# A change to a kernel

A Trainium2 kernel in Tile for eight cores. Each change is traced through the code before it is run; then its result is given, and at the end why.

## The inputs

From the reference program:

~~~python
kernel_name = 'mk_seq_postln_d1_jaxref_r8_2254fb'
~~~

The reference program's inputs, by name, type and shape, before any split over the cores:

~~~text
L0_attn_x: bfloat16 [2, 1024, 128]
L0_attn_in_w: bfloat16 [128, 512]
L0_attn_conv_w: bfloat16 [256, 1, 4]
L0_attn_conv_b: bfloat16 [256]
L0_attn_x_proj_w: bfloat16 [256, 96]
L0_attn_dt_w: bfloat16 [64, 256]
L0_attn_dt_b: bfloat16 [256]
L0_attn_A_log: bfloat16 [256, 16]
L0_attn_D: bfloat16 [256]
L0_attn_out_w: bfloat16 [256, 128]
L0_attn_norm_w: bfloat16 [128]
L0_ffn_centroids: bfloat16 [8, 128]
L0_ffn_ln_g: bfloat16 [8, 128]
L0_ffn_ln_b: bfloat16 [8, 128]
L0_ffn_w1: bfloat16 [8, 128, 512]
L0_ffn_b1: bfloat16 [8, 512]
L0_ffn_w2: bfloat16 [8, 512, 128]
L0_ffn_b2: bfloat16 [8, 128]
~~~

## The kernel

This version passes the check below.

~~~python
import math
import concourse.bass as bass
from concourse import mybir
AF = mybir.ActivationFunctionType
ALU = mybir.AluOpType
GROUP = [list(range(8))]
EPS = 1e-5
NEG = -1e30
def input_shard_spec():
    return {
        "L0_attn_x": ("core_a", None, None),
        "L0_attn_dt_w": (None, "core_b"),
        "L0_attn_dt_b": ("core_b",),
        "L0_attn_A_log": ("core_b", "hbm"),
        "L0_attn_D": ("core_b",),
    }
def kernel(tc, ins, outs):
    nc = tc.nc
    ctx = []
    def enter(cm):
        v = cm.__enter__()
        ctx.append(cm)
        return v
    try:
        body(tc, nc, ins, outs, enter)
    finally:
        for cm in reversed(ctx):
            cm.__exit__(None, None, None)
def body(tc, nc, ins, outs, enter):
    bf, fh, f32 = mybir.dt.bfloat16, mybir.dt.float16, mybir.dt.float32
    I = lambda n: ins["L0_attn_" + n]
    F = lambda n: ins["L0_ffn_" + n]
    out = outs[0]
    V, G, S, T = nc.vector, nc.gpsimd, nc.scalar, nc.tensor
    cst = enter(tc.sbuf_pool(name="cst", bufs=1))
    wk = enter(tc.sbuf_pool(name="wk", bufs=2))
    pA = enter(tc.psum_pool(name="pA", bufs=4))
    pB = enter(tc.psum_pool(name="pB", bufs=2))
    pY = enter(tc.psum_pool(name="pY", bufs=1))
    pO = enter(tc.psum_pool(name="pO", bufs=1))
    dr = enter(tc.tile_pool(name="dr", bufs=1, space=bass.MemoryType.DRAM))
    def C(name, shape, dt=f32):
        return cst.tile(shape, dt, name=name)
    def PA(shape=(128, 512), dt=f32):
        return pA.tile(list(shape), dt, name="a", tag="a")
    xq = C("xq", [128, 8, 128], bf)
    yr = [C(f"yr{c}", [128, 8, 64], bf) for c in range(2)]
    ev = [C(f"ev{c}", [128, 8, 128], bf) for c in range(2)]
    cc = enter(tc.collective(replica_groups=GROUP, shared_outs=[xq[:], yr[0][:], yr[1][:], ev[0][:], ev[1][:]], sems=5))
    enter(tc.manual_schedule())
    def a2a(dst, src, sem):
        i = cc.remote_dma_broadcast_einops(dst[:], src, remote_sem=cc.sems[sem], rearrange="R p S f -> S p R f")
        cc.wait_inc(cc.sems[sem], i, acquire=[dst[:]])
    xr = [C(f"xr{c}", [128, 4, 128], bf) for c in range(2)]
    xsrc = I("x")[0].rearrange("(c p a) d -> c p a d", c=2, a=4)
    win = C("win", [128, 512], bf)
    cvb = C("cvb", [128, 256, 4], bf)
    nw = C("nw", [128, 1], bf)
    cb = C("cb", [128, 2], bf)
    xpw = C("xpw", [128, 2, 96], bf)
    dtw = C("dtw", [64, 128], bf)
    dtb = C("dtb", [1, 128], bf)
    alog = C("alog", [128, 8], bf)
    xs = C("xs", [128, 8, 128], bf)
    outw = C("outw", [128, 2, 128], bf)
    w1 = C("w1", [128, 8, 512], bf)
    w2 = C("w2", [128, 8, 4, 128], bf)
    glc = C("glc", [24, 128], bf)
    b1x = C("b1x", [33, 512], bf)
    b2 = C("b2", [8, 128], bf)
    Dv = C("Dv", [128, 1], bf)
    ld = nc.sync.dma_start
    ld(out=xr[0][:], in_=xsrc[0])
    ld(out=win[:], in_=I("in_w")[:, :])
    ld(out=cvb[:].rearrange("p d k -> p (d k)"), in_=I("conv_w")[:, :, :].rearrange("d o k -> o (d k)").to_broadcast([128, 1024]))
    S.dma_start(out=nw[:], in_=I("norm_w")[:].unsqueeze(1))
    ld(out=xpw[:], in_=I("x_proj_w")[:, :].rearrange("(k p) j -> p k j", k=2))
    ld(out=dtw[:], in_=I("dt_w")[:, :])
    ld(out=xr[1][:], in_=xsrc[1])
    ld(out=cb[:], in_=I("conv_b")[:].rearrange("(k p) -> p k", k=2))
    ld(out=dtb[:], in_=I("dt_b")[:].unsqueeze(0))
    ld(out=alog[:], in_=I("A_log")[:, :])
    ld(out=glc[16:24, :], in_=F("centroids")[:, :])
    ld(out=w1[:], in_=F("w1")[:, :, :].rearrange("e d f -> d e f"))
    ld(out=outw[:], in_=I("out_w")[:, :].rearrange("(h p) d -> p h d", h=2))
    ld(out=Dv[:], in_=I("D")[:].unsqueeze(1))
    ld(out=xs[:].rearrange("p s d -> p (s d)"), in_=I("x")[0].rearrange("(p s) d -> p (s d)", s=8))
    ld(out=b2[:], in_=F("b2")[:, :])
    ld(out=w2[:].rearrange("p e k d -> p e (k d)"), in_=F("w2")[:, :, :].rearrange("e (p k) d -> p e (k d)", k=4))
    S.preload_act_table_set("silu_and_others")
    zz = C("zz", [128, 512], bf)
    V.memset(zz[:], 0.0)
    id32 = C("id32", [128, 128], f32)
    G.memset(id32[:], 0.0)
    G.affine_select(out=id32[:], in_=id32[:], compare_op=ALU.not_equal, fill=1.0, base=0,
                    pattern=[[-1, 128]], channel_multiplier=1)
    ones = C("ones", [1, 512], fh)
    pw = C("pw", [128, 4], f32)
    hT = C("hT", [128, 1027], fh)
    kc = C("kc", [128, 4], f32)
    V.memset(pw[:], -0.5)
    V.memset(hT[:, 0:3], 0.0)
    V.memset(kc[:, 0:1], EPS * EPS)
    V.memset(kc[:, 1:2], EPS)
    V.memset(kc[:, 2:3], math.log(2.0))
    V.memset(kc[:, 3:4], 1.0)
    idb = C("idb", [128, 128], bf)
    idh = C("idh", [128, 128], fh)
    rhx = C("rhx", [128, 144], bf)
    V.tensor_copy(idh[:], id32[:])
    V.tensor_copy(idb[:], id32[:])
    def fill(n, pool=None):
        w = PA()
        for i in range(n):
            T.matmul(w[:], lhsT=zz[:, 0:128], rhs=zz[:], start=True, stop=True)
    V.memset(b1x[:], 0.0)
    fill(4)
    dve_pid = V.partition_id()
    dhV, nhV = (dve_pid // 2) % 2, dve_pid % 2
    sp_pid = nc.sync.partition_id()
    nhS = sp_pid % 2
    wc = C("wc", [128, 4, 256], fh)
    cb32 = C("cb32", [128, 2])
    nw32 = C("nw32", [128, 1])
    wres = C("wres", [128, 128], fh)
    Dd = C("Dd", [128, 128], fh)
    An = C("An", [128, 8])
    u = C("u", [128, 2, 1024], fh)
    uf = u[:].rearrange("p k t -> p (k t)")
    sres = C("sres", [128, 2, 512], f32)
    BT = C("BT", [128, 8, 8], fh)
    duT = C("duT", [128, 8, 128], fh)
    dlt = C("dlt", [128, 1024], f32)
    st = [C(f"st{n}", [128, 1024], bf) for n in range(8)]
    Cbc = [C(f"Cbc{c}", [128, 8, 512], fh) for c in range(2)]
    fr = [dict() for _ in range(2)]
    def stats(c):
        ssq = wk.tile([128, 4], f32, name="ssq")
        junk = wk.tile([128, 2, 128], f32, name="junk")
        junk2 = wk.tile([128, 2, 128], f32, name="junk2")
        for a in range(2):
            S.activation(junk[:, a, :], xr[c][:, a, :], AF.Square, accum_out=ssq[:, a:a + 1])
        for a in range(2, 4):
            V.scalar_tensor_tensor(out=junk2[:, a - 2, :], in0=xr[c][:, a, :], scalar=1.0, in1=xr[c][:, a, :],
                                   op0=ALU.mult, op1=ALU.mult, accum_out=ssq[:, a:a + 1])
        fr[c]["ssq"] = ssq
    def rfac(c):
        ssq = fr[c]["ssq"]
        ms = wk.tile([128, 4], f32, name="ms")
        G.tensor_scalar(out=ms[:], in0=ssq[:], scalar1=1.0 / 128, scalar2=EPS, op0=ALU.mult, op1=ALU.add)
        rr = wk.tile([128, 4], fh, name="rr")
        G.tensor_tensor(out=rr[:], in0=ms[:], in1=pw[:], op=ALU.pow)
        fr[c]["rr"] = rr
    def trans(c):
        tp = PA((128, 4, 128), bf)
        for a in range(4):
            T.transpose(tp[:, a, :], xr[c][:, a, :], idb[:])
        xt = wk.tile([128, 4, 128], fh, name="xt")
        S.copy(xt[:], tp[:])
        fr[c]["xt"] = xt
    def rbc(c):
        rb = PA((128, 4, 128))
        for a in range(4):
            T.matmul(rb[:, a, :], lhsT=fr[c]["rr"][:, a:a + 1].to_broadcast([128, 128]), rhs=idh[:], start=True, stop=True)
        V.tensor_tensor(out=hT[:, 3 + c * 512:3 + (c + 1) * 512].rearrange("d (p a) -> d a p", a=4),
                        in0=fr[c]["xt"][:], in1=rb[:], op=ALU.mult)
    def conv_mm(c, m, ks):
        if ks[0] == 0:
            fr[c]["up", m] = PA()
        up = fr[c]["up", m]
        for k in ks:
            T.matmul(up[:], lhsT=wc[:, k, m * 128:(m + 1) * 128], rhs=hT[:, c * 512 + k:c * 512 + k + 512],
                     start=(k == 0), stop=(k == 3))
    def conv_act(c, m):
        S.activation(u[:, m, c * 512:(c + 1) * 512], fr[c]["up", m][:], AF.Silu, bias=cb32[:, m:m + 1])
    def conv(c, m):
        conv_mm(c, m, range(4))
        conv_act(c, m)
    def res_mm(c):
        rp = PA()
        T.matmul(rp[:], lhsT=wres[:], rhs=hT[:, 3 + c * 512:3 + (c + 1) * 512], start=True, stop=True)
        fr[c]["rp"] = rp
    def res_act(c):
        S.activation(sres[:, c, :], fr[c]["rp"][:], AF.Silu)
    pj = [dict() for _ in range(2)]
    wdt = C("wdt", [128, 2, 128], fh)
    def prep_dt():
        xpt = PA((64, 2, 128), bf)
        for k in range(2):
            T.transpose(xpt[:, k, :], xpw[:, k, 0:64], idb[:])
        xT = C("xpT", [64, 2, 128], bf)
        S.copy(xT[:], xpt[:])
        fr[0]["xpT"] = xT
    def prep_wdt():
        xT = fr[0]["xpT"]
        wp = PA((128, 2, 128))
        for k in range(2):
            T.matmul(wp[:, k, :], lhsT=xT[:, k, :], rhs=dtw[:], start=True, stop=True)
        V.tensor_copy(wdt[:], wp[:])
    def proj_b(c):
        pb = PA((128, 4, 16))
        for t in range(4):
            for k in range(2):
                T.matmul(pb[:, t, :], lhsT=u[:, k, c * 512 + t * 128:c * 512 + (t + 1) * 128], rhs=xpw[:, k, 64:80],
                         start=(k == 0), stop=(k == 1))
        V.tensor_copy(BT[:, 4 * c:4 * c + 4, :], pb[:, :, bass.ds(nhV * 8, 8)])
    def proj_c(c, eng):
        sl = slice(c * 512, (c + 1) * 512)
        pc = PA((16, 512))
        for k in range(2):
            T.matmul(pc[:], lhsT=xpw[:, k, 80:96], rhs=u[:, k, sl], start=(k == 0), stop=(k == 1))
        cs = wk.tile([16, 512], fh, name="cs")
        if eng is V:
            V.tensor_copy(cs[:], pc[:])
        else:
            S.copy(cs[:], pc[:])
        scr = dr.tile([16, 512], fh, name=f"scr{c}")
        nc.sync.dma_start(out=scr[:], in_=cs[:])
        for hf in range(2):
            nc.sync.dma_start(out=Cbc[c][:, 4 * hf:4 * hf + 4, :],
                              in_=scr[bass.ds(nhS * 8 + 4 * hf, 4), :].unsqueeze(0).to_broadcast([128, 4, 512]))
    def proj_x(c, eng):
        px = PA()
        T.matmul(px[:], lhsT=dtb[:], rhs=ones[:], start=True, stop=False)
        for k in range(2):
            T.matmul(px[:], lhsT=wdt[:, k, :], rhs=u[:, k, c * 512:(c + 1) * 512], start=False, stop=(k == 1))
        ab = wk.tile([128, 512], f32, name="ab")
        if eng is V:
            V.tensor_scalar(out=ab[:].bitcast(mybir.dt.uint32), in0=px[:].bitcast(mybir.dt.uint32), scalar1=0x7FFFFFFF, scalar2=None, op0=ALU.bitwise_and)
        else:
            S.activation(ab[:], px[:], AF.Abs)
        pj[c]["px"], pj[c]["ab"] = px, ab
    def splus(c):
        px, ab = pj[c]["px"], pj[c]["ab"]
        ex = wk.tile([128, 512], f32, name="ex")
        S.activation(ex[:], ab[:], AF.Exp, scale=-1.0)
        ln = wk.tile([128, 512], f32, name="ln")
        S.activation(ln[:], ex[:], AF.Ln, bias=1.0)
        pj[c]["px"], pj[c]["ln"] = px, ln
    def delta(c):
        sl = slice(c * 512, (c + 1) * 512)
        V.scalar_tensor_tensor(out=dlt[:, sl], in0=pj[c]["px"][:], scalar=0.0, in1=pj[c]["ln"][:], op0=ALU.max, op1=ALU.add)
        du = wk.tile([128, 512], fh, name="du")
        V.tensor_tensor(out=du[:], in0=dlt[:, sl], in1=uo[:, sl], op=ALU.mult)
        pj[c]["du"] = du
    def dutr(c):
        du = pj[c]["du"]
        pt = PA((128, 4, 128), fh)
        for t in range(4):
            T.transpose(pt[:, t, :], du[:, t * 128:(t + 1) * 128], idh[:])
        V.tensor_copy(duT[:, 4 * c:4 * c + 4, :], pt[:])
    uo = C("uo", [128, 1024], fh)
    def uown(c):
        V.tensor_copy(uo[:, c * 512:(c + 1) * 512], uf[:, bass.ds(dhV * 1024 + c * 512, 512)])
    dgs = {}
    def diag(c, n):
        d = wk.tile([128, 4, 128], fh, name="dg", bufs=8)
        G.affine_select(out=d[:], in_=BT[:, 4 * c:4 * c + 4, n].unsqueeze(2).to_broadcast([128, 4, 128]),
                        compare_op=ALU.is_equal, fill=0.0, base=0, pattern=[[0, 4], [-1, 128]], channel_multiplier=1)
        dgs[c, n] = d
    dAs, bds = {}, {}
    def expA(c, n):
        d = wk.tile([128, 512], f32, name="dA", bufs=9)
        S.activation(d[:], dlt[:, c * 512:(c + 1) * 512], AF.Exp, scale=An[:, n:n + 1])
        dAs[c, n] = d
    def bdm(c, n):
        bd = pB.tile([128, 512], f32, name="bd")
        for t in range(4):
            T.matmul(bd[:, t * 128:(t + 1) * 128], lhsT=duT[:, 4 * c + t, :], rhs=dgs[c, n][:, t, :], start=True, stop=True)
        bds[c, n] = bd
    def scan(c, n):
        V.tensor_tensor_scan(out=st[n][:, c * 512:(c + 1) * 512], data0=dAs[c, n][:], data1=bds[c, n][:],
                             initial=(0.0 if c == 0 else st[n][:, 511:512]), op0=ALU.mult, op1=ALU.add)
    ys = [None, None]
    def cmul(c, n, eng):
        sc = wk.tile([128, 512], bf, name="sc", bufs=6)
        eng.tensor_tensor(out=sc[:], in0=st[n][:, c * 512:(c + 1) * 512], in1=Cbc[c][:, n, :], op=ALU.mult)
        scs[c, n] = sc
    def ymm(c, n):
        if n == 0:
            ys[c] = pY.tile([128, 512], f32, name="y")
        T.matmul(ys[c][:], lhsT=idb[:], rhs=scs.pop((c, n))[:], start=(n == 0), stop=(n == 7))
    scs = {}
    def ymd(c):
        T.matmul(ys[c][:], lhsT=Dd[:], rhs=uo[:, c * 512:(c + 1) * 512], start=False, stop=False)
    def gate(c):
        yg = wk.tile([128, 8, 64], bf, name="yg")
        V.tensor_tensor(out=yg[:], in0=ys[c][:].rearrange("d (j s) -> d s j", s=8),
                        in1=sres[:, c, :].rearrange("d (j s) -> d s j", s=8), op=ALU.mult)
        a2a(yr[c], yg[:], 1 + c)
    MB = C("MB", [128, 2, 512], bf)
    glT = C("glT", [128, 24])
    iot = C("iot", [128, 8], mybir.dt.uint32)
    LM = C("LM", [128, 8, 128], bf)
    CE = C("CE", [33, 8, 32], bf)
    ohs = [C(f"oh{c}", [128, 4, 32], bf) for c in range(2)]
    owx = C("owx", [128, 2, 144], bf)
    xqT = C("xqT", [128, 2, 128], bf)
    avg = C("avg", [128, 128], f32)
    def consts_late():
        G.iota(iot[:], pattern=[[1, 8]], base=0, channel_multiplier=0)
        G.memset(CE[0:32], 1.0)
        G.affine_select(out=CE[0:32], in_=CE[0:32], compare_op=ALU.is_equal, fill=0.0, base=0,
                        pattern=[[-1, 8], [1, 32]], channel_multiplier=0)
        G.affine_select(out=CE[0:32], in_=CE[0:32], compare_op=ALU.is_equal, fill=0.0, base=0,
                        pattern=[[0, 8], [-1, 32]], channel_multiplier=1)
        G.memset(CE[32:33], NEG)
        G.affine_select(out=CE[32:33], in_=CE[32:33], compare_op=ALU.not_equal, fill=0.0, base=0,
                        pattern=[[-1, 8], [1, 32]], channel_multiplier=0)
        for o in ohs:
            G.memset(o[:], 0.0)
        G.memset(avg[:], 1.0 / 128)
    def loads_pool():
        G.dma_start(out=glc[0:8, :], in_=F("ln_g")[:, :])
        G.dma_start(out=glc[8:16, :], in_=F("ln_b")[:, :])
        G.dma_start(out=b1x[0:8, :], in_=F("b1")[:, :])
    def prep_gl():
        gp = PA((128, 24), bf)
        T.transpose(gp[:], glc[:], idb[0:24, 0:24])
        V.tensor_copy(glT[:], gp[:])
    def lmask():
        lf = LM[:].rearrange("p e c -> p (e c)")
        for g in range(2):
            V.tensor_copy(lf[:, 516 * g:516 * g + 484:161], glT[:, 8 + 4 * g:12 + 4 * g])
    def mb_mm(g, js):
        if js[0] < 0:
            pj[0]["mb", g] = PA()
        mp = pj[0]["mb", g]
        for j in js:
            if j < 0:
                T.matmul(mp[:], lhsT=CE[:, 4 * g:4 * g + 4, :], rhs=b1x[:], start=True, stop=False)
            else:
                T.matmul(mp[:], lhsT=LM[:, 4 * g + j, :], rhs=w1[:, 4 * g + j, :], start=False, stop=(j == 3))
    def mb_act(g, eng):
        (V.tensor_copy if eng is V else S.copy)(MB[:, g, :], pj[0]["mb", g][:])
    pa = {}
    def prep_aff1():
        mp = PA((128, 8))
        T.matmul(mp[:], lhsT=avg[:], rhs=glT[:, 16:24], start=True, stop=True)
        ot = PA((128, 2, 128), bf)
        for h in range(2):
            T.transpose(ot[:, h, :], outw[:, h, :], idb[:])
        pa["mp"], pa["ot"] = mp, ot
    def prep_affv():
        c2 = C("c2", [128, 8])
        V.tensor_tensor(out=c2[:], in0=glT[:, 16:24], in1=pa["mp"][:], op=ALU.subtract)
        pa["c2"] = c2
    def prep_affo():
        oT = C("oT", [128, 2, 128])
        S.copy(oT[:], pa["ot"][:])
        pa["oT"] = oT
        G.tensor_scalar(out=rhx[:, 0:128], in0=id32[:], scalar1=2.0, scalar2=1.0, op0=ALU.mult, op1=ALU.mult)
        G.tensor_copy(owx[:, :, 0:128], outw[:])
    def prep_aff2():
        oc = PA((128, 2, 8))
        for h in range(2):
            T.matmul(oc[:, h, :], lhsT=pa["oT"][:, h, :], rhs=pa["c2"][:], start=True, stop=True)
        pa["oc"] = oc
    def prep_aff3():
        c2, oc = pa["c2"], pa["oc"]
        V.tensor_copy(owx[:, :, 128:136], oc[:])
        V.tensor_scalar(out=rhx[:, 128:136], in0=c2[:], scalar1=2.0, scalar2=None, op0=ALU.mult)
        V.scalar_tensor_tensor(out=rhx[:, 136:144], in0=c2[:], scalar=2.0, in1=rhx[:, 128:136], op0=ALU.mult, op1=ALU.subtract)
        V.tensor_tensor(out=owx[:, :, 136:144], in0=oc[:], in1=owx[:, :, 128:136], op=ALU.subtract)
    def prep_x():
        xp = PA((128, 2, 128), bf)
        for b in range(2):
            T.transpose(xp[:, b, :], xq[:, 4 * b, :], idb[:])
        pa["xp"] = xp
    def prep_xa():
        S.copy(xqT[:], pa["xp"][:])
    def tail(c):
        po = pO.tile([128, 144], f32, name="po")
        for q in range(5):
            for b in range(2):
                ob = po[64 * b:64 * b + 64, :]
                if q == 0:
                    T.matmul(ob, lhsT=xqT[:, b, 64 * c:64 * c + 64], rhs=rhx[:], start=True, stop=False)
                else:
                    T.matmul(ob, lhsT=yr[c][:, 4 * b + q - 1, :], rhs=owx[:, (q - 1) // 2, :], start=False, stop=(q == 4))
        yield 0
        bs = wk.tile([128, 6], f32, name="bs")
        V.bn_stats(out=bs[:], in_=po[:, 0:128])
        mv = wk.tile([128, 2], f32, name="mv")
        V.bn_aggr(out=mv[:], in_=bs[:])
        rs = wk.tile([128, 4], f32, name="rs")
        S.activation(rs[:, 0:1], mv[:, 1:2], AF.Ln, scale=1.0 + EPS, bias=kc[:, 0:1])
        S.activation(rs[:, 1:2], rs[:, 0:1], AF.Exp, scale=-0.5)
        S.activation(rs[:, 2:3], mv[:, 1:2], AF.Ln, bias=kc[:, 1:2])
        S.activation(rs[:, 3:4], rs[:, 2:3], AF.Exp, scale=-0.5, bias=kc[:, 2:3])
        af = wk.tile([128, 8], f32, name="af")
        V.tensor_copy(af[:], po[:, 128:136])
        V.tensor_tensor(out=af[:], in0=af[:], in1=po[:, 136:144], op=ALU.add)
        mx = wk.tile([128, 8], f32, name="mx")
        V.max(out=mx[:], in_=af[:])
        yield 1
        xn = wk.tile([128, 128], bf, name="xn")
        V.tensor_scalar(out=xn[:], in0=po[:, 0:128], scalar1=mv[:, 0:1], scalar2=rs[:, 1:2], op0=ALU.subtract, op1=ALU.mult)
        ix = wk.tile([128, 8], mybir.dt.uint32, name="ix")
        V.max_index(out=ix[:], in_max=mx[:], in_values=af[:])
        oh = ohs[c]
        V.tensor_tensor(out=oh[:, :, 0:8], in0=iot[:].unsqueeze(1).to_broadcast([128, 4, 8]),
                        in1=ix[:, 0:1].unsqueeze(1).to_broadcast([128, 4, 8]), op=ALU.is_equal)
        tp = PA((128, 128), bf)
        T.transpose(tp[:], xn[:], idb[:])
        xnT = wk.tile([128, 128], bf, name="xnT")
        yield 2
        S.copy(xnT[:], tp[:])
        hs = {}
        def zexp(es, zs, dve):
            for e, zp in zip(es, zs):
                for k in range(4):
                    T.matmul(zp[:, k, :], lhsT=w1[:, e, k::4], rhs=xe[:, e, :], start=(k == 0), stop=False)
            for k in range(4):
                for e, zp in zip(es, zs):
                    j = e % 4
                    T.matmul(zp[:, k, :], lhsT=MB[32 * j:32 * j + 32, e // 4, k::4], rhs=ohT[32 * j:32 * j + 32, :],
                             start=False, stop=(k == 3))
            for e, zp in zip(es, zs):
                h = wk.tile([128, 4, 128], bf, name="h", bufs=9)
                if e in dve:
                    V.tensor_scalar(out=h[:], in0=zp[:], scalar1=0.0, scalar2=None, op0=ALU.max)
                else:
                    S.activation(h[:], zp[:], AF.Relu)
                hs[e] = h
        def second(e):
            for k in range(4):
                T.matmul(fp, lhsT=hs[e][:, k, :], rhs=w2[:, e, k, :], start=False, stop=(e == 7 and k == 3))
        xe = wk.tile([128, 8, 128], bf, name="xe")
        for e in range(8):
            if c == 0:
                G.tensor_scalar(out=xe[:, e, :], in0=xnT[:], scalar1=glT[:, e:e + 1], scalar2=1.0, op0=ALU.mult, op1=ALU.mult)
            else:
                V.tensor_scalar(out=xe[:, e, :], in0=xnT[:], scalar1=glT[:, e:e + 1], scalar2=None, op0=ALU.mult)
        to = PA((128, 128), bf)
        T.transpose(to[:], oh[:].rearrange("p a b -> p (a b)"), idb[:])
        ohT = wk.tile([128, 128], bf, name="ohT")
        S.copy(ohT[:], to[:])
        if c == 0:
            zexp(range(0, 4), [PA((128, 4, 128)) for _ in range(4)], ())
            yield 25
        al = wk.tile([128, 4], f32, name="al")
        V.tensor_scalar(out=al[:, 0:1], in0=mx[:, 0:1], scalar1=rs[:, 3:4], scalar2=-160.0, op0=ALU.mult, op1=ALU.max)
        S.activation(al[:, 1:2], al[:, 0:1], AF.Exp, scale=-0.5)
        x2 = wk.tile([128, 128], f32, name="x2")
        V.tensor_scalar(out=x2[:], in0=po[:, 0:128], scalar1=mv[:, 0:1], scalar2=rs[:, 3:4], op0=ALU.subtract, op1=ALU.mult)
        yield 3
        if c == 1:
            zexp(range(0, 4), [PA((128, 4, 128)) for _ in range(4)], (1, 3))
        yield 4
        alp = wk.tile([128, 2], f32, name="alp")
        V.tensor_scalar(out=alp[:, 0:1], in0=al[:, 1:2], scalar1=1.0, scalar2=None, op0=ALU.add)
        V.reciprocal(alp[:, 1:2], alp[:, 0:1])
        fp = pY.tile([128, 512], f32, name="y")[:, 0:128]
        zexp(range(4, 8), [pB.tile([128, 4, 128], f32, name="bd") for _ in range(2)] + [PA((128, 4, 128)) for _ in range(2)], (5, 7))
        yield 5
        T.matmul(fp, lhsT=ohT[0:8, :], rhs=b2[:], start=True, stop=False)
        for e in range(8):
            second(e)
        yield 6
        o = wk.tile([128, 128], f32, name="o")
        V.scalar_tensor_tensor(out=o[:], in0=fp, scalar=alp[:, 1:2], in1=x2[:], op0=ALU.mult, op1=ALU.add)
        bs2 = wk.tile([128, 6], f32, name="bs2")
        V.bn_stats(out=bs2[:], in_=o[:])
        mv2 = wk.tile([128, 2], f32, name="mv2")
        V.bn_aggr(out=mv2[:], in_=bs2[:])
        r2 = wk.tile([128, 2], f32, name="r2")
        S.activation(r2[:, 0:1], mv2[:, 1:2], AF.Ln, bias=kc[:, 1:2])
        S.activation(r2[:, 1:2], r2[:, 0:1], AF.Exp, scale=-0.5)
        on = wk.tile([128, 128], bf, name="on")
        V.tensor_scalar(out=on[:], in0=o[:], scalar1=mv2[:, 0:1], scalar2=r2[:, 1:2], op0=ALU.subtract, op1=ALU.mult)
        i = cc.remote_dma_broadcast_einops(ev[c][:], on[:], remote_sem=cc.sems[3 + c], repeat="R p f -> S p R f")
        cc.wait_inc(cc.sems[3 + c], i, acquire=[ev[c][:]])
        dst = out[:, c * 512:(c + 1) * 512, :].rearrange("b (j s) d -> b j (s d)", s=8)
        nc.sync.dma_start(out=dst, in_=ev[c][:].rearrange("p r d -> p (r d)"))
        yield 7
    stats(0)
    loads_pool()
    trans(0)
    fill(4)
    rfac(0)
    V.memset(ones[:], 1.0)
    V.memset(b1x[32:33, :], 1.0)
    V.tensor_copy(nw32[:], nw[:])
    wcm = lambda m: V.scalar_tensor_tensor(
        out=wc[:, :, 128 * m:128 * m + 128], in0=cvb[:, 128 * m:128 * m + 128, :].rearrange("p d k -> p k d"), scalar=nw32[:, 0:1],
        in1=win[:, 128 * m:128 * m + 128].unsqueeze(1).to_broadcast([128, 4, 128]), op0=ALU.mult, op1=ALU.mult)
    wcm(0)
    prep_dt()
    rbc(0)
    trans(1)
    V.tensor_copy(cb32[:], cb[:])
    wcm(1)
    fill(1)
    stats(1)
    consts_late()
    rfac(1)
    V.memset(LM[:], 0.0)
    conv(0, 0)
    conv(0, 1)
    prep_wdt()
    prep_gl()
    lmask()
    S.preload_act_table_set("natural_log_exp_and_others")
    proj_x(0, V)
    S.activation(An[:], alog[:], AF.Exp)
    splus(0)
    proj_b(0)
    proj_c(0, V)
    rbc(1)
    V.tensor_scalar(out=An[:], in0=An[:], scalar1=-1.0, scalar2=None, op0=ALU.mult)
    uown(0)
    for n in range(8):
        diag(0, n)
    mb_mm(0, (-1, 0, 1, 2, 3))
    prep_aff1()
    fill(2)
    delta(0)
    expA(0, 0)
    prep_affv()
    V.tensor_scalar(out=wres[:], in0=win[:, bass.ds(dhV * 128 + 256, 128)], scalar1=nw32[:, 0:1], scalar2=None, op0=ALU.mult)
    dutr(0)
    conv_mm(1, 0, (0, 1))
    for n in range(1, 8):
        expA(0, n)
    bdm(0, 0)
    bdm(0, 1)
    mb_act(0, V)
    S.preload_act_table_set("silu_and_others")
    POOLN = (0, 2, 3, 5, 6)
    a2a(xq, xs[:], 0)
    conv_mm(1, 0, (2, 3))
    conv_act(1, 0)
    scan(0, 0)
    bdm(0, 2)
    conv_mm(1, 1, (0, 1))
    scan(0, 1)
    bdm(0, 3)
    conv_mm(1, 1, (2, 3))
    conv_act(1, 1)
    V.tensor_scalar(out=Dd[:], in0=id32[:], scalar1=Dv[:, 0:1], scalar2=0.5, op0=ALU.mult, op1=ALU.mult)
    scan(0, 2)
    bdm(0, 4)
    res_mm(0)
    res_act(0)
    fill(1)
    scan(0, 3)
    bdm(0, 5)
    cmul(0, 0, G)
    cmul(0, 2, G)
    cmul(0, 1, V)
    ymm(0, 0)
    proj_x(1, S)
    res_mm(1)
    res_act(1)
    S.preload_act_table_set("natural_log_exp_and_others")
    splus(1)
    proj_b(1)
    proj_c(1, S)
    cmul(0, 3, G)
    scan(0, 4)
    bdm(0, 6)
    ymm(0, 1)
    ymd(0)
    diag(1, 0)
    uown(1)
    scan(0, 5)
    bdm(0, 7)
    diag(1, 1)
    ymm(0, 2)
    ymm(0, 3)
    fill(1)
    cmul(0, 4, V)
    cmul(0, 5, G)
    scan(0, 6)
    prep_x()
    ymm(0, 4)
    diag(1, 2)
    cmul(0, 6, G)
    for n in range(3, 8):
        diag(1, n)
    fill(3)
    delta(1)
    expA(1, 0)
    dutr(1)
    expA(1, 1)
    prep_xa()
    for n in range(2, 8):
        expA(1, n)
    scan(0, 7)
    bdm(1, 0)
    bdm(1, 1)
    cmul(0, 7, V)
    ymm(0, 5)
    ymm(0, 6)
    ymm(0, 7)
    t0 = tail(0)
    prep_affo()
    scan(1, 0)
    gate(0)
    bdm(1, 2)
    prep_aff2()
    fill(1)
    mb_mm(1, (-1, 0))
    scan(1, 1)
    bdm(1, 3)
    mb_mm(1, (1, 2, 3))
    mb_act(1, S)
    cmul(1, 0, G)
    cmul(1, 1, V)
    prep_aff3()
    scan(1, 2)
    bdm(1, 4)
    ymm(1, 0)
    ymm(1, 1)
    ymd(1)
    cmul(1, 2, G)
    next(t0)
    scan(1, 3)
    bdm(1, 5)
    fill(1)
    next(t0)
    cmul(1, 3, G)
    scan(1, 4)
    bdm(1, 6)
    next(t0)
    ymm(1, 2)
    fill(2)
    scan(1, 5)
    bdm(1, 7)
    fill(1)
    next(t0)
    cmul(1, 4, V)
    cmul(1, 5, G)
    ymm(1, 3)
    scan(1, 6)
    cmul(1, 6, V)
    ymm(1, 4)
    ymm(1, 6)
    scan(1, 7)
    cmul(1, 7, V)
    ymm(1, 5)
    ymm(1, 7)
    gate(1)
    next(t0)
    next(t0)
    next(t0)
    next(t0)
    t1 = tail(1)
    next(t1)
    fill(4)
    next(t1)
    next(t1)
    next(t1)
    next(t0)
    for _ in t1:
        pass
~~~

## The check

Each version is built for the chip and then run in the instruction-level simulator with its race detector on. The run must end, and the outputs must be finite and agree with the reference within bounds. A version can fail by a data race, a semaphore race, a deadlock, NaN or inf, wrong values, a read of memory that it has not written, or a refusal by the build. The simulator fills memory that was never written with NaN and refuses most reads of bytes that still belong to an earlier tile. Tile gives a tile its slot at its first write; tiles of one tag take their slots in the order in which the code first writes them, while other ready work may be reordered; a deadlock over slots is found when the kernel is built. The race detector takes semaphore waits and drains, with what follows from them, as order. Queue order serves between TensorE's matmuls and transposes, except in the row-tile case below; on another engine it does not order a compute instruction's write after an earlier compute instruction's read, whatever the distance. It also counts as data races, when nothing orders them, two engines on one PSUM bank and 32-partition quadrant, reads included; two matmuls from different row tiles of one tiling mode into one bank and quadrant; and two Pool instructions in which different Q7 cores both read or both write the same 16 partitions, the cores being counted from each operand's start partition. A wait on an engine's compute instruction covers its earlier compute instructions. Most reads of SBUF or PSUM bytes last written under another tensor's name are refused, padding included.

## Change 1, to the kernel above

~~~diff
--- before.py
+++ after.py
@@ -86,7 +86,6 @@
     ld(out=Dv[:], in_=I("D")[:].unsqueeze(1))
     ld(out=xs[:].rearrange("p s d -> p (s d)"), in_=I("x")[0].rearrange("(p s) d -> p (s d)", s=8))
     ld(out=b2[:], in_=F("b2")[:, :])
-    ld(out=w2[:].rearrange("p e k d -> p e (k d)"), in_=F("w2")[:, :, :].rearrange("e (p k) d -> p e (k d)", k=4))
     S.preload_act_table_set("silu_and_others")
     zz = C("zz", [128, 512], bf)
     V.memset(zz[:], 0.0)
@@ -109,10 +108,10 @@
     rhx = C("rhx", [128, 144], bf)
     V.tensor_copy(idh[:], id32[:])
     V.tensor_copy(idb[:], id32[:])
-    def fill(n, pool=None):
-        w = PA()
+    pob = pO.tile([128, 512], f32, name="po")
+    def fill(n):
         for i in range(n):
-            T.matmul(w[:], lhsT=zz[:, 0:128], rhs=zz[:], start=True, stop=True)
+            T.matmul(pob[:, 144:512], lhsT=zz[:, 0:128], rhs=zz[:, 0:368], start=True, stop=True)
     V.memset(b1x[:], 0.0)
     fill(4)
     dve_pid = V.partition_id()
@@ -197,23 +196,25 @@
         for k in range(2):
             T.matmul(wp[:, k, :], lhsT=xT[:, k, :], rhs=dtw[:], start=True, stop=True)
         V.tensor_copy(wdt[:], wp[:])
+    def load_w2():
+        ld(out=w2[:].rearrange("p e k d -> p e (k d)"), in_=F("w2")[:, :, :].rearrange("e (p k) d -> p e (k d)", k=4))
     def proj_b(c):
         pb = PA((128, 4, 16))
         for t in range(4):
             for k in range(2):
                 T.matmul(pb[:, t, :], lhsT=u[:, k, c * 512 + t * 128:c * 512 + (t + 1) * 128], rhs=xpw[:, k, 64:80],
                          start=(k == 0), stop=(k == 1))
-        V.tensor_copy(BT[:, 4 * c:4 * c + 4, :], pb[:, :, bass.ds(nhV * 8, 8)])
-    def proj_c(c, eng):
-        sl = slice(c * 512, (c + 1) * 512)
+        pj[c]["pb"] = pb
+    def bcopy(c):
+        V.tensor_copy(BT[:, 4 * c:4 * c + 4, :], pj[c]["pb"][:, :, bass.ds(nhV * 8, 8)])
+    def proj_c(c):
         pc = PA((16, 512))
         for k in range(2):
-            T.matmul(pc[:], lhsT=xpw[:, k, 80:96], rhs=u[:, k, sl], start=(k == 0), stop=(k == 1))
+            T.matmul(pc[:], lhsT=xpw[:, k, 80:96], rhs=u[:, k, c * 512:(c + 1) * 512], start=(k == 0), stop=(k == 1))
+        pj[c]["pc"] = pc
+    def ccopy(c, eng):
         cs = wk.tile([16, 512], fh, name="cs")
-        if eng is V:
-            V.tensor_copy(cs[:], pc[:])
-        else:
-            S.copy(cs[:], pc[:])
+        (V.tensor_copy if eng is V else S.copy)(cs[:], pj[c]["pc"][:])
         scr = dr.tile([16, 512], fh, name=f"scr{c}")
         nc.sync.dma_start(out=scr[:], in_=cs[:])
         for hf in range(2):
@@ -248,7 +249,9 @@
         pt = PA((128, 4, 128), fh)
         for t in range(4):
             T.transpose(pt[:, t, :], du[:, t * 128:(t + 1) * 128], idh[:])
-        V.tensor_copy(duT[:, 4 * c:4 * c + 4, :], pt[:])
+        pj[c]["pt"] = pt
+    def ducopy(c):
+        V.tensor_copy(duT[:, 4 * c:4 * c + 4, :], pj[c]["pt"][:])
     uo = C("uo", [128, 1024], fh)
     def uown(c):
         V.tensor_copy(uo[:, c * 512:(c + 1) * 512], uf[:, bass.ds(dhV * 1024 + c * 512, 512)])
@@ -349,19 +352,26 @@
         oT = C("oT", [128, 2, 128])
         S.copy(oT[:], pa["ot"][:])
         pa["oT"] = oT
-        G.tensor_scalar(out=rhx[:, 0:128], in0=id32[:], scalar1=2.0, scalar2=1.0, op0=ALU.mult, op1=ALU.mult)
-        G.tensor_copy(owx[:, :, 0:128], outw[:])
     def prep_aff2():
         oc = PA((128, 2, 8))
         for h in range(2):
             T.matmul(oc[:, h, :], lhsT=pa["oT"][:, h, :], rhs=pa["c2"][:], start=True, stop=True)
-        pa["oc"] = oc
+        ocs = C("ocs", [128, 2, 8])
+        S.copy(ocs[:], oc[:])
+        pa["oc"] = ocs
     def prep_aff3():
         c2, oc = pa["c2"], pa["oc"]
-        V.tensor_copy(owx[:, :, 128:136], oc[:])
-        V.tensor_scalar(out=rhx[:, 128:136], in0=c2[:], scalar1=2.0, scalar2=None, op0=ALU.mult)
-        V.scalar_tensor_tensor(out=rhx[:, 136:144], in0=c2[:], scalar=2.0, in1=rhx[:, 128:136], op0=ALU.mult, op1=ALU.subtract)
-        V.tensor_tensor(out=owx[:, :, 136:144], in0=oc[:], in1=owx[:, :, 128:136], op=ALU.subtract)
+        G.tensor_scalar(out=rhx[:, 0:128], in0=id32[:], scalar1=2.0, scalar2=1.0, op0=ALU.mult, op1=ALU.mult)
+        G.tensor_copy(owx[:, :, 0:128], outw[:])
+        c22 = C("c22", [128, 8])
+        G.tensor_copy(owx[:, :, 128:136], oc[:])
+        G.tensor_scalar(out=c22[:], in0=c2[:], scalar1=2.0, scalar2=1.0, op0=ALU.mult, op1=ALU.mult)
+        G.tensor_copy(rhx[:, 128:136], c22[:])
+        G.tensor_tensor(out=rhx[:, 136:144], in0=c22[:], in1=rhx[:, 128:136], op=ALU.subtract)
+        G.tensor_tensor(out=owx[:, :, 136:144], in0=oc[:], in1=owx[:, :, 128:136], op=ALU.subtract)
+    w1g = C("w1g", [128, 8, 512], bf)
+    def prep_w1g(e):
+        S.mul(w1g[:, e, :], w1[:, e, :], glT[:, e:e + 1])
     def prep_x():
         xp = PA((128, 2, 128), bf)
         for b in range(2):
@@ -370,7 +380,7 @@
     def prep_xa():
         S.copy(xqT[:], pa["xp"][:])
     def tail(c):
-        po = pO.tile([128, 144], f32, name="po")
+        po = pob[:, 0:144]
         for q in range(5):
             for b in range(2):
                 ob = po[64 * b:64 * b + 64, :]
@@ -386,84 +396,80 @@
         rs = wk.tile([128, 4], f32, name="rs")
         S.activation(rs[:, 0:1], mv[:, 1:2], AF.Ln, scale=1.0 + EPS, bias=kc[:, 0:1])
         S.activation(rs[:, 1:2], rs[:, 0:1], AF.Exp, scale=-0.5)
-        S.activation(rs[:, 2:3], mv[:, 1:2], AF.Ln, bias=kc[:, 1:2])
-        S.activation(rs[:, 3:4], rs[:, 2:3], AF.Exp, scale=-0.5, bias=kc[:, 2:3])
         af = wk.tile([128, 8], f32, name="af")
         V.tensor_copy(af[:], po[:, 128:136])
         V.tensor_tensor(out=af[:], in0=af[:], in1=po[:, 136:144], op=ALU.add)
         mx = wk.tile([128, 8], f32, name="mx")
         V.max(out=mx[:], in_=af[:])
         yield 1
+        ix = wk.tile([128, 8], mybir.dt.uint32, name="ix")
+        V.max_index(out=ix[:], in_max=mx[:], in_values=af[:])
         xn = wk.tile([128, 128], bf, name="xn")
         V.tensor_scalar(out=xn[:], in0=po[:, 0:128], scalar1=mv[:, 0:1], scalar2=rs[:, 1:2], op0=ALU.subtract, op1=ALU.mult)
-        ix = wk.tile([128, 8], mybir.dt.uint32, name="ix")
-        V.max_index(out=ix[:], in_max=mx[:], in_values=af[:])
         oh = ohs[c]
         V.tensor_tensor(out=oh[:, :, 0:8], in0=iot[:].unsqueeze(1).to_broadcast([128, 4, 8]),
                         in1=ix[:, 0:1].unsqueeze(1).to_broadcast([128, 4, 8]), op=ALU.is_equal)
+        yield 2
         tp = PA((128, 128), bf)
         T.transpose(tp[:], xn[:], idb[:])
         xnT = wk.tile([128, 128], bf, name="xnT")
-        yield 2
         S.copy(xnT[:], tp[:])
+        to = PA((128, 128), bf)
+        T.transpose(to[:], oh[:].rearrange("p a b -> p (a b)"), idb[:])
+        ohT = wk.tile([128, 128], bf, name="ohT")
+        if c == 0:
+            S.copy(ohT[:], to[:])
+        else:
+            V.tensor_copy(ohT[:], to[:])
+        S.activation(rs[:, 2:3], mv[:, 1:2], AF.Ln, bias=kc[:, 1:2])
+        S.activation(rs[:, 3:4], rs[:, 2:3], AF.Exp, scale=-0.5, bias=kc[:, 2:3])
+        yield 3
         hs = {}
         def zexp(es, zs, dve):
-            for e, zp in zip(es, zs):
-                for k in range(4):
-                    T.matmul(zp[:, k, :], lhsT=w1[:, e, k::4], rhs=xe[:, e, :], start=(k == 0), stop=False)
             for k in range(4):
                 for e, zp in zip(es, zs):
                     j = e % 4
                     T.matmul(zp[:, k, :], lhsT=MB[32 * j:32 * j + 32, e // 4, k::4], rhs=ohT[32 * j:32 * j + 32, :],
-                             start=False, stop=(k == 3))
+                             start=(k == 0), stop=False)
             for e, zp in zip(es, zs):
+                for k in range(4):
+                    T.matmul(zp[:, k, :], lhsT=w1g[:, e, k::4], rhs=xnT[:], start=False, stop=(k == 3))
                 h = wk.tile([128, 4, 128], bf, name="h", bufs=9)
                 if e in dve:
                     V.tensor_scalar(out=h[:], in0=zp[:], scalar1=0.0, scalar2=None, op0=ALU.max)
                 else:
                     S.activation(h[:], zp[:], AF.Relu)
                 hs[e] = h
-        def second(e):
-            for k in range(4):
-                T.matmul(fp, lhsT=hs[e][:, k, :], rhs=w2[:, e, k, :], start=False, stop=(e == 7 and k == 3))
-        xe = wk.tile([128, 8, 128], bf, name="xe")
-        for e in range(8):
-            if c == 0:
-                G.tensor_scalar(out=xe[:, e, :], in0=xnT[:], scalar1=glT[:, e:e + 1], scalar2=1.0, op0=ALU.mult, op1=ALU.mult)
-            else:
-                V.tensor_scalar(out=xe[:, e, :], in0=xnT[:], scalar1=glT[:, e:e + 1], scalar2=None, op0=ALU.mult)
-        to = PA((128, 128), bf)
-        T.transpose(to[:], oh[:].rearrange("p a b -> p (a b)"), idb[:])
-        ohT = wk.tile([128, 128], bf, name="ohT")
-        S.copy(ohT[:], to[:])
-        if c == 0:
-            zexp(range(0, 4), [PA((128, 4, 128)) for _ in range(4)], ())
-            yield 25
+        zexp(range(0, 4), [PA((128, 4, 128)) for _ in range(4)], (1, 3) if c else ())
+        yield 4
         al = wk.tile([128, 4], f32, name="al")
         V.tensor_scalar(out=al[:, 0:1], in0=mx[:, 0:1], scalar1=rs[:, 3:4], scalar2=-160.0, op0=ALU.mult, op1=ALU.max)
         S.activation(al[:, 1:2], al[:, 0:1], AF.Exp, scale=-0.5)
         x2 = wk.tile([128, 128], f32, name="x2")
         V.tensor_scalar(out=x2[:], in0=po[:, 0:128], scalar1=mv[:, 0:1], scalar2=rs[:, 3:4], op0=ALU.subtract, op1=ALU.mult)
-        yield 3
-        if c == 1:
-            zexp(range(0, 4), [PA((128, 4, 128)) for _ in range(4)], (1, 3))
-        yield 4
         alp = wk.tile([128, 2], f32, name="alp")
         V.tensor_scalar(out=alp[:, 0:1], in0=al[:, 1:2], scalar1=1.0, scalar2=None, op0=ALU.add)
         V.reciprocal(alp[:, 1:2], alp[:, 0:1])
+        yield 5
+        if c == 0:
+            z2 = [PA((128, 4, 128)) for _ in range(4)]
+        else:
+            z2 = [pB.tile([128, 4, 128], f32, name="bd") for _ in range(2)] + [PA((128, 4, 128)) for _ in range(2)]
+        zexp(range(4, 8), z2, (5, 7) if c else ())
+        yield 6
         fp = pY.tile([128, 512], f32, name="y")[:, 0:128]
-        zexp(range(4, 8), [pB.tile([128, 4, 128], f32, name="bd") for _ in range(2)] + [PA((128, 4, 128)) for _ in range(2)], (5, 7))
-        yield 5
         T.matmul(fp, lhsT=ohT[0:8, :], rhs=b2[:], start=True, stop=False)
         for e in range(8):
-            second(e)
-        yield 6
+            for k in range(4):
+                T.matmul(fp, lhsT=hs[e][:, k, :], rhs=w2[:, e, k, :], start=False, stop=(e == 7 and k == 3))
+        yield 7
         o = wk.tile([128, 128], f32, name="o")
         V.scalar_tensor_tensor(out=o[:], in0=fp, scalar=alp[:, 1:2], in1=x2[:], op0=ALU.mult, op1=ALU.add)
         bs2 = wk.tile([128, 6], f32, name="bs2")
         V.bn_stats(out=bs2[:], in_=o[:])
         mv2 = wk.tile([128, 2], f32, name="mv2")
         V.bn_aggr(out=mv2[:], in_=bs2[:])
+        yield 8
         r2 = wk.tile([128, 2], f32, name="r2")
         S.activation(r2[:, 0:1], mv2[:, 1:2], AF.Ln, bias=kc[:, 1:2])
         S.activation(r2[:, 1:2], r2[:, 0:1], AF.Exp, scale=-0.5)
@@ -473,7 +479,7 @@
         cc.wait_inc(cc.sems[3 + c], i, acquire=[ev[c][:]])
         dst = out[:, c * 512:(c + 1) * 512, :].rearrange("b (j s) d -> b j (s d)", s=8)
         nc.sync.dma_start(out=dst, in_=ev[c][:].rearrange("p r d -> p (r d)"))
-        yield 7
+        yield 9
     stats(0)
     loads_pool()
     trans(0)
@@ -500,158 +506,167 @@
     conv(0, 1)
     prep_wdt()
     prep_gl()
-    lmask()
+    uown(0)
     S.preload_act_table_set("natural_log_exp_and_others")
     proj_x(0, V)
     S.activation(An[:], alog[:], AF.Exp)
     splus(0)
     proj_b(0)
-    proj_c(0, V)
+    bcopy(0)
+    proj_c(0)
+    ccopy(0, V)
     rbc(1)
-    V.tensor_scalar(out=An[:], in0=An[:], scalar1=-1.0, scalar2=None, op0=ALU.mult)
-    uown(0)
+    G.tensor_scalar(out=An[:], in0=An[:], scalar1=-1.0, scalar2=1.0, op0=ALU.mult, op1=ALU.mult)
     for n in range(8):
         diag(0, n)
+    prep_aff1()
+    prep_affo()
+    delta(0)
+    lmask()
     mb_mm(0, (-1, 0, 1, 2, 3))
-    prep_aff1()
-    fill(2)
-    delta(0)
-    expA(0, 0)
     prep_affv()
     V.tensor_scalar(out=wres[:], in0=win[:, bass.ds(dhV * 128 + 256, 128)], scalar1=nw32[:, 0:1], scalar2=None, op0=ALU.mult)
+    conv_mm(1, 0, (0, 1))
     dutr(0)
-    conv_mm(1, 0, (0, 1))
-    for n in range(1, 8):
+    ducopy(0)
+    expA(0, 0)
+    mb_act(0, S)
+    for n in range(1, 5):
         expA(0, n)
     bdm(0, 0)
     bdm(0, 1)
-    mb_act(0, V)
     S.preload_act_table_set("silu_and_others")
     POOLN = (0, 2, 3, 5, 6)
+    load_w2()
     a2a(xq, xs[:], 0)
+    scan(0, 0)
     conv_mm(1, 0, (2, 3))
     conv_act(1, 0)
-    scan(0, 0)
+    conv_mm(1, 1, (0, 1, 2, 3))
+    conv_act(1, 1)
+    scan(0, 1)
     bdm(0, 2)
-    conv_mm(1, 1, (0, 1))
-    scan(0, 1)
-    bdm(0, 3)
-    conv_mm(1, 1, (2, 3))
-    conv_act(1, 1)
-    V.tensor_scalar(out=Dd[:], in0=id32[:], scalar1=Dv[:, 0:1], scalar2=0.5, op0=ALU.mult, op1=ALU.mult)
-    scan(0, 2)
-    bdm(0, 4)
     res_mm(0)
     res_act(0)
-    fill(1)
+    res_mm(1)
+    res_act(1)
+    scan(0, 2)
+    bdm(0, 3)
+    prep_aff2()
+    prep_aff3()
+    bdm(0, 4)
+    proj_x(1, S)
+    S.preload_act_table_set("natural_log_exp_and_others")
+    expA(0, 5)
+    splus(1)
+    proj_b(1)
+    proj_c(1)
+    ccopy(1, S)
+    expA(0, 6)
+    expA(0, 7)
     scan(0, 3)
+    V.tensor_scalar(out=Dd[:], in0=id32[:], scalar1=Dv[:, 0:1], scalar2=0.5, op0=ALU.mult, op1=ALU.mult)
     bdm(0, 5)
     cmul(0, 0, G)
     cmul(0, 2, G)
     cmul(0, 1, V)
+    scan(0, 4)
     ymm(0, 0)
-    proj_x(1, S)
-    res_mm(1)
-    res_act(1)
-    S.preload_act_table_set("natural_log_exp_and_others")
-    splus(1)
-    proj_b(1)
-    proj_c(1, S)
+    mb_mm(1, (-1, 0, 1))
+    bdm(0, 6)
+    mb_mm(1, (2, 3))
+    mb_act(1, S)
     cmul(0, 3, G)
-    scan(0, 4)
-    bdm(0, 6)
+    bcopy(1)
+    uown(1)
     ymm(0, 1)
     ymd(0)
+    ymm(0, 2)
+    cmul(0, 4, V)
     diag(1, 0)
-    uown(1)
+    diag(1, 1)
     scan(0, 5)
     bdm(0, 7)
-    diag(1, 1)
-    ymm(0, 2)
     ymm(0, 3)
-    fill(1)
-    cmul(0, 4, V)
+    prep_x()
     cmul(0, 5, G)
+    ymm(0, 4)
+    delta(1)
+    dutr(1)
+    prep_xa()
+    expA(1, 0)
     scan(0, 6)
-    prep_x()
-    ymm(0, 4)
     diag(1, 2)
     cmul(0, 6, G)
     for n in range(3, 8):
         diag(1, n)
-    fill(3)
-    delta(1)
-    expA(1, 0)
-    dutr(1)
-    expA(1, 1)
-    prep_xa()
-    for n in range(2, 8):
+    ducopy(1)
+    scan(0, 7)
+    for n in range(1, 8):
         expA(1, n)
-    scan(0, 7)
     bdm(1, 0)
+    ymm(0, 5)
     bdm(1, 1)
+    ymm(0, 6)
     cmul(0, 7, V)
-    ymm(0, 5)
-    ymm(0, 6)
     ymm(0, 7)
+    for e in range(5):
+        prep_w1g(e)
     t0 = tail(0)
-    prep_affo()
     scan(1, 0)
     gate(0)
     bdm(1, 2)
-    prep_aff2()
-    fill(1)
-    mb_mm(1, (-1, 0))
+    fill(2)
     scan(1, 1)
     bdm(1, 3)
-    mb_mm(1, (1, 2, 3))
-    mb_act(1, S)
+    fill(2)
     cmul(1, 0, G)
     cmul(1, 1, V)
-    prep_aff3()
     scan(1, 2)
+    next(t0)
     bdm(1, 4)
     ymm(1, 0)
     ymm(1, 1)
     ymd(1)
     cmul(1, 2, G)
-    next(t0)
     scan(1, 3)
+    cmul(1, 3, G)
     bdm(1, 5)
     fill(1)
-    next(t0)
-    cmul(1, 3, G)
+    ymm(1, 2)
+    next(t0)
+    for e in range(5, 8):
+        prep_w1g(e)
     scan(1, 4)
     bdm(1, 6)
-    next(t0)
-    ymm(1, 2)
-    fill(2)
+    ymm(1, 3)
+    cmul(1, 4, G)
+    next(t0)
+    next(t0)
     scan(1, 5)
+    next(t0)
     bdm(1, 7)
-    fill(1)
-    next(t0)
-    cmul(1, 4, V)
     cmul(1, 5, G)
-    ymm(1, 3)
+    ymm(1, 4)
     scan(1, 6)
-    cmul(1, 6, V)
-    ymm(1, 4)
+    cmul(1, 6, G)
+    ymm(1, 5)
+    scan(1, 7)
     ymm(1, 6)
-    scan(1, 7)
     cmul(1, 7, V)
-    ymm(1, 5)
     ymm(1, 7)
     gate(1)
-    next(t0)
     next(t0)
     next(t0)
     next(t0)
     t1 = tail(1)
     next(t1)
     fill(4)
+    next(t0)
     next(t1)
     next(t1)
+    next(t0)
     next(t1)
-    next(t0)
     for _ in t1:
         pass
+    next(t0, None)
~~~

### Trace

1. The hunks in order.
- The `w2` load moves into `load_w2()`, on the sync queue, called before the first `a2a`.
- `fill` now writes `pob[:, 144:512]`, the one `pO` bank, and takes no `pA` slot.
- `proj_b`, `proj_c` and `dutr` are split from their copies (`bcopy`, `ccopy`, `ducopy`), so `pA` tiles are held in `pj`.
- `prep_affo`, `prep_aff2` and `prep_aff3` change: `oc` is copied to `ocs` by ScalarE and the rest moves to Pool, with a new `c22`. `w1g` is new (8 KiB) and `xe` goes.
- `tail` takes `po = pob[:, 0:144]`, puts the `MB` matmuls first, uses `w1g` with `xnT`, and has ten yields.
- The main sequence is reordered.

2. New names and shapes. `fill` streams `zz[:, 0:368]` into 512-144 = 368 columns, which agrees. `w1g[:, e, :]` is written from `w1` and `glT[:, e:e+1]`; e = 0..4 come before `t0 = tail(0)`, e = 5..7 after the second `next(t0)`. `zexp(0..3)` is the fifth step and `zexp(4..7)` the seventh, so all are written first. The growth is 8 KiB less 4 KiB for `xe`, and listed tiles come to about 180 KiB of the roughly 208 usable. Space closes.

3. Pool operands. `ocs` exists because Pool has no PSUM access, as the Trainium skill says under PSUM; `G.tensor_copy(owx[:, :, 128:136], oc[:])` now reads SBUF. The other operands `c2`, `c22`, `rhx`, `owx`, `outw`, `id32` and `An` are all SBUF and start at partition 0, so the cores' partitions match. Values: `c22` = 2·c2, `rhx[:, 136:144]` = c22 - bf16(c22), the same residual as before. All 144 columns of `rhx` and `owx` are written before `tail(0)`.

4. Does `fill` destroy `po`? Each `fill` has `start=True` on the same bank as `po`. The PSUM page says this clears bits, not data. The five q-steps of `po` are consecutive on TensorE within one `next`, so no fill falls inside an accumulation. The two `b` halves lie in different quadrants, so their own starts do not meet. Data survives.

5. Can `fill` meet a VectorE read of that bank? Order: first `next(t0)` writes `po`, then `fill(1)` after `bdm(1, 5)`, then the second `next(t0)` reads `po[:, 0:128]`. The fill bytes are disjoint from those read, so a byte-only dependency would leave this pair open. Both are in one tensor `pob`, though, and Tile's bank tracking serializes two engines on one bank within a tensor. The same holds for `fill(4)` between `next(t1)` and its statistics. Between the second and sixth `next(t0)`, when `po` is read by `xn` and `x2`, no fill is issued. Closed by `pob` being a single tile.

6. Does `tail(1)` overwrite `po` too early? The `t0` calls are: 1 after `scan(1, 2)`, 2 after `ymm(1, 2)`, 3 and 4 after `cmul(1, 4, G)`, 5 after `scan(1, 5)`, 6 to 8 after `gate(1)`. Step 6 contains `x2`, the last read of `po`. `t1 = tail(1)` begins after step 8. Tracked as a write after read on `pob`.

7. `pA` slots, four, first part. In order: tp0, xpt, rb0, tp1, up00, up01, wp, gp, px0 (8), pb0 (9), pc0 (10), rb1 (11), mp (12), ot (13), mb0 (14), up10 (15), pt0 (16). Tile 12 needs one of px0, pb0, pc0 and rb1 free; the last reader of px0, `delta(0)`, is coded after `prep_aff1()`. Is that a cycle? `delta(0)` on VectorE needs `ln` from `splus(0)` and `uo` from `uown(0)`; ahead of it on VectorE stand `bcopy`, `ccopy` and `rbc(1)`, all fed by earlier TensorE work. ScalarE reaches `splus(0)` before the `oT` copy. No cycle. Tiles 13 to 16 need a slot each, and pc0 (ccopy done), rb1, px0, ot and mp, read by `prep_affv`, all have their last reader coded ahead of `dutr(0)`.

8. Middle part: ahead of up11 (17), rp0 (18), rp1 (19), oc (20) and px1 (21) the code has the last readers of ot, mb0 (`mb_act(0, S)`), up10 (`conv_act(1, 0)`), pt0 (`ducopy(0)`) and up11 (`conv_act(1, 1)`); pb1 (22) and pc1 (23) come after the two `res_act`; mb1 (24) comes after the `ocs` copy; xp (25) can take the slot of pc1, freed by `ccopy(1, S)`, while px1 is still held for `delta(1)`, which is coded after `prep_x()`. Ahead of `delta(1)` on VectorE are `bcopy(1)`, `uown(1)`, `cmul(0, 4, V)` and `scan(0, 5)`. `scan(0, 5)` needs `bdm(0, 5)` and `expA(0, 5)`, both earlier on their queues. No cycle. pt1 (26) comes after `bcopy(1)`, which frees pb1 and is issued earlier.

9. Last part: tp (27) and to (28) come after `mb_act(1, S)` and `delta(1)`, which free mb1 and px1; z0..z3 (29-32) need xp, pt1, tp, to, all copied earlier. z4..z7 (33-36) need the first four Relus. In `tail(1)`, 37-38 and 39-42 likewise; its last four take two `bd` slots, free after `scan(1, 6)` and `scan(1, 7)`, and two `pA`. The `k`-outer loop first writes e in tile order.

10. Other tags. `pB`: `bdm(0, 2)` needs `scan(0, 0)`, coded before; `bdm(0, 7)` needs `scan(0, 5)`, before; `bdm(1, 1)` needs `scan(0, 7)`, before. `dA`, nine: `expA(1, 7)` is the sixteenth and needs `scan(0, 6)`. `sc`, six: `cmul(1, 3)` is the twelfth and needs `ymm(0, 5)`; `cmul(1, 7)` needs `ymm(1, 1)`. `h`, nine: the tenth, e = 1 of `tail(1)`, needs the `fp` matmuls of t0 step 8, earlier. `y`: fp1 needs t0 step 9, called before `tail(1)` gets there. Slots close.

11. `zexp` accumulation. `start=(k == 0)` on the `MB` matmul clears the whole bank; k = 1..3 find clear bits and overwrite their own columns. Then `w1g` adds with `start=False`. Each bank sees only one 32-row tile j, and the K = 128 matmuls are another tiling mode. Reuse of a bank by another j passes through the Relu read. Math: the sum over d of w1·g·xn equals the old w1·(g·xn), with one bf16 rounding moved.

12. Activation sets and late loads. Silu uses (`conv_act(1, ·)`, `res_act`) fall between the silu preload and the natural-log preload; `expA(0, 5)` comes after it. `w2` is loaded long before t0 step 8, with a tracked dependency. `lmask()` comes after `LM` is zeroed and before `mb_mm(0, ...)`. `uown(0)` precedes `delta(0)`.

13. `S.mul` with a `[128, 1]` scalar: the ScalarE page allows per-partition scale operands; whether this builder call takes one is a small residual doubt.

14. Weighing: no fault was met. The riskiest access is `fill` in the bank that VectorE reads as `po`; the single tile `pob`, with its bank-level dependency, closes it. The forecast is a pass.

Verdict before the run: it passes the check (chance of passing: 82 in 100).

### Result

The version passed the check.

## Why change 1 passed

A near version read memory that it had not written, or went out of bounds:

~~~text
concourse.bass_interp.WorkerFailure: Worker process crashed during simulation: 1 (exit code 1), 2 (exit code 1), 3 (exit code 1), 4 (exit code 1), 5 (exit code 1), 7 (exit code 1), 8 (exit code 1)
Worker 1 raised RuntimeError: Attempt to read data for sbuf tensor st3_205 (id: 52) accessed memory that's uninitialized
(The other workers' errors are in this exception's `raised`, and on stderr.)
~~~

From that version to this one:

~~~diff
--- before.py
+++ after.py
@@ -630,6 +630,6 @@
     ymd(1)
     cmul(1, 2, G)
+    scan(1, 3)
     cmul(1, 3, G)
-    scan(1, 3)
     bdm(1, 5)
     fill(1)
~~~

The near version broke in the reordered main sequence. `st[n]` has two 512-column halves. `scan(0, 3)` writes `st[3][:, 0:512]`, and only `scan(1, 3)` writes `st[3][:, 512:1024]`. `cmul(1, 3, G)` reads that second half through `in0=st[n][:, c * 512:(c + 1) * 512]`.

A helper emits its instruction where it is called, and Tile records dependencies from the accesses traced so far. A read emitted before its only writer therefore has no writer to wait for. In this version `scan(1, 3)` is the line directly before `cmul(1, 3, G)`, so Pool's multiply waits for VectorE's scan.

The near version differs only in having those two lines the other way round. Its message, "sbuf tensor st3_205" accessed memory that's "uninitialized", names the tensor. The message prints no instruction, but the reader can only be `cmul(1, 3, G)`: the other reads of `st[3]`, by `cmul(0, 3, G)` and as the `initial` of `scan(1, 3)`, take the half that `scan(0, 3)` has already written. The rule comes from the check, which refuses reads of unwritten memory, together with the code's order.

Every other `cmul` here also follows its own scan: for instance `cmul(1, 4, G)` comes after `scan(1, 4)` and `cmul(1, 7, V)` after `scan(1, 7)`. In `tail`, `w1g` is complete before its first reader: entries 5 to 7 are written before the seventh `next(t0)`.

On a chip. No chip run of this version is shown, and a pass in the simulator leaves that open.

The trace in hindsight. The forecast was right. Recounted, step 7's tile numbers run from zero (`tp0` is 0, `px0` is 8).

Steps 2 and 10 to 12 agree with the code, but the trace never compared each moved `cmul` with its `scan`. Step 10 treats `st` readers only as holders of `sc`, `dA` and `bd` slots, and step 14 calls `fill` the riskiest access, so the order that broke the near version went untested.

The result settles step 13's doubt: `S.mul` with `glT[:, e:e + 1]` builds and gives right values. It also agrees with step 5's ordering of `fill` against VectorE reads of `pob` in the simulator.

To carry over. When a change reorders calls that each emit an instruction, pair every moved read with the write of exactly its slice and check that the write is emitted first; an earlier write to another half of the same tile does not count.
